# A change to a kernel

A Trainium2 kernel in Tile for eight cores. Each change is traced through the code before it is run; then its result is given, and at the end why.

## The inputs

From the reference program:

~~~python
kernel_name = 'mk_macaron_d1_jaxref_r4_912a2f'
_drawn_inputs = setup_float32
def setup_float32(seed: int=0):
    np.random.seed(seed)
    _w = jnp.asarray
    def _L0_attn_setup():
        import jax, jax.numpy as jnp
        import numpy as np
        D_MODEL = 256
        B, S = (4, 512)
        key = jax.random.key(0)
        k1, k2, k3 = jax.random.split(key, 3)
        scale = 1.0 / np.sqrt(D_MODEL)
        x = jax.random.normal(k1, (B, S, D_MODEL), dtype=jnp.float32)
        Wq = jax.random.normal(k2, (D_MODEL, D_MODEL), dtype=jnp.float32) * scale
        bq = jnp.zeros((D_MODEL,), dtype=jnp.float32)
        Wk = jax.random.normal(k3, (D_MODEL, D_MODEL), dtype=jnp.float32) * scale
        bk = jnp.zeros((D_MODEL,), dtype=jnp.float32)
        return {'x': x, 'Wq': Wq, 'bq': bq, 'Wk': Wk, 'bk': bk}
    _L0_attn_in = _L0_attn_setup()
    def _L0_ffn_setup():
        import jax, jax.numpy as jnp
        import numpy as np
        BLOCK = 16
        _GRID = jnp.array([0.0, 0.5, 1.0, 1.5, 2.0, 3.0, 4.0, 6.0], dtype=jnp.float32)
        _MID = jnp.array([0.25, 0.75, 1.25, 1.75, 2.5, 3.5, 5.0], dtype=jnp.float32)
        def fp4_quant_dequant(x):
            shape = x.shape
            xb = x.reshape(shape[:-1] + (shape[-1] // BLOCK, BLOCK))
            scale = jnp.max(jnp.abs(xb), axis=-1, keepdims=True) / 6.0
            scale = jnp.maximum(scale, jnp.float32(1e-12))
            xn = xb / scale
            idx = jnp.searchsorted(_MID, jnp.abs(xn))
            q = _GRID[idx] * jnp.sign(xn) * scale
            return q.reshape(shape)
        def fp4_linear(x, w):
            xq = fp4_quant_dequant(x)
            wq = fp4_quant_dequant(w)
            return jnp.einsum('bsk,nk->bsn', xq, wq)
        key = jax.random.key(0)
        k1, k2, k3, k4 = jax.random.split(key, 4)
        H, I = (256, 704)
        x = jax.random.normal(k1, (4, 1024, H), dtype=jnp.float32)
        w_gate = jax.random.normal(k2, (I, H), dtype=jnp.float32) * 0.02
        w_up = jax.random.normal(k3, (I, H), dtype=jnp.float32) * 0.02
        w_down = jax.random.normal(k4, (H, I), dtype=jnp.float32) * 0.02
        return {'x': x, 'w_gate': w_gate, 'w_up': w_up, 'w_down': w_down}
    _L0_ffn_in = _L0_ffn_setup()
    _d = {'L0_attn_x': _L0_attn_in['x'], 'L0_attn_Wq': _L0_attn_in['Wq'], 'L0_attn_bq': _L0_attn_in['bq'], 'L0_attn_Wk': _L0_attn_in['Wk'], 'L0_attn_bk': _L0_attn_in['bk'], 'L0_ffn_w_gate': _L0_ffn_in['w_gate'], 'L0_ffn_w_up': _L0_ffn_in['w_up'], 'L0_ffn_w_down': _L0_ffn_in['w_down']}
    _x0 = _d['L0_attn_x']
    _d['L0_attn_x'] = jax.random.normal(jax.random.fold_in(jax.random.key(0), 1), (32, 512, 256), dtype=_x0.dtype)
    del _x0
    return _d
def setup_float32(seed=0):
    import zlib
    import numpy as np
    out = dict(_drawn_inputs(seed))
    spreads = {'L0_attn_bq': (0.0, 0.8), 'L0_attn_bk': (0.0, 0.8)}
    factors = {'L0_ffn_w_gate': 2.695}
    for name, (base, spread) in spreads.items():
        noise = np.random.default_rng([zlib.crc32(name.encode()), seed]).standard_normal(out[name].shape)
        drawn = base * np.exp(spread * noise) if base else spread * noise
        out[name] = jnp.asarray(drawn.astype(out[name].dtype))
    for name, factor in factors.items():
        out[name] = (out[name] * factor).astype(out[name].dtype)
    return out
def setup_inputs():
    return {k: jnp.asarray(v).astype(jnp.bfloat16) for k, v in setup_float32(0).items()}
~~~

## The kernel

This version passes the check below.

~~~python
import concourse.bass as bass
from concourse import mybir
from concourse.masks import make_identity
dt = mybir.dt
ALU = mybir.AluOpType
AF = mybir.ActivationFunctionType
AX = mybir.AxisListType
PSUM = bass.MemoryType.PSUM
BF = dt.bfloat16
F32 = dt.float32
D = 256
FF = 704
NB = 4
NT = 4
S = 512
P14 = float(2.0 ** 14)
RND = float(1.5 * 2.0 ** 32)
EPS = 1e-5
FLOOR = 1e-12
def input_shard_spec():
    c8 = ("core_a", "core_b", "hbm")
    return {
        "L0_attn_x": (c8, None, None),
        "L0_ffn_w_gate": (("core_b", "hbm"), "core_a"),
        "L0_ffn_w_up": (("core_b", "hbm"), "core_a"),
        "L0_ffn_w_down": ("hbm", ("core_a", "core_b")),
    }
PE_COL = 0.5
START = {"PE": 2000, "ACT": 3500, "DVE": 1500, "POOL": 1900, "NET": 0, "SP": 0}
class Plan:
    def __init__(self, caps, banks):
        self.ops, self.caps, self.banks = [], caps, banks
        self.bank_of = {}
    def op(self, eng, dur, fn, r=(), w=(), use=(), prio=0.0):
        self.ops.append(dict(eng=eng, dur=dur, fn=fn, r=list(r), w=list(w), use=list(use), prio=prio, i=len(self.ops)))
    @staticmethod
    def lat(a, b):
        if a == "NET":
            return 0
        if a == b:
            return {"DVE": 65, "ACT": 150, "POOL": 90, "PE": 0}.get(a, 0)
        if a == "PE":
            return 200
        return 160
    def schedule(self):
        writers, done, users = {}, {}, {}
        for o in self.ops:
            for t in o["w"]:
                writers[t] = writers.get(t, 0) + 1
            for u in o["use"]:
                users[u] = users.get(u, 0) + 1
        for o in self.ops:
            for t in o["r"]:
                assert t in writers, t
        t_eng = dict(START)
        ends = {}
        slots = {c: [] for c in self.caps}
        holder = {}
        live = {}
        left = list(self.ops)
        order = []
        def bank_options(u):
            for opt in self.banks[u[0]]:
                t = 0
                for k in opt:
                    prev = holder.get(k)
                    if prev is not None:
                        if users[prev] > 0:
                            t = None
                            break
                        t = max(t, ends[prev])
                if t is not None:
                    yield t, opt
        def resource_time(o):
            t = 0
            for u in o["use"]:
                if u in live:
                    continue
                c = u[0]
                if c in self.banks:
                    opts = list(bank_options(u))
                    if not opts:
                        return None
                    t = max(t, min(opts)[0] + 170)
                else:
                    s = slots[c]
                    if len(s) >= self.caps[c]:
                        old = s[len(s) - self.caps[c]]
                        if users[old] > 0:
                            return None
                        t = max(t, ends[old] + 150)
            return t
        while left:
            best = None
            per = {}
            for o in left:
                rt = 0
                for t in o["r"]:
                    if writers[t] > 0:
                        rt = None
                        break
                    for (tt, e) in done[t]:
                        v = tt + self.lat(e, o["eng"])
                        if v > rt:
                            rt = v
                if rt is None:
                    continue
                q = resource_time(o)
                if q is None:
                    continue
                st = max(t_eng[o["eng"]], rt, q)
                per.setdefault(o["eng"], []).append((st, o["prio"], o["i"], o))
            assert per, [(o["eng"], o["r"], o["use"]) for o in left[:12]]
            for e, c in per.items():
                m = min(x[0] for x in c)
                x = min((x for x in c if x[0] <= m + 60), key=lambda x: (x[1], x[2]))
                if best is None or x[0] < best[0]:
                    best = x
            st, _, _, o = best
            end = st + o["dur"]
            t_eng[o["eng"]] = end
            for u in o["use"]:
                if u not in live:
                    live[u] = True
                    if u[0] in self.banks:
                        opt = min(bank_options(u), key=lambda x: (max(x[0] + 170, st), self.banks[u[0]].index(x[1])))[1]
                        for k in opt:
                            holder[k] = u
                        self.bank_of[u] = opt[0]
                    else:
                        slots[u[0]].append(u)
                users[u] -= 1
                ends[u] = max(ends.get(u, 0), end)
            for t in o["w"]:
                writers[t] -= 1
                done.setdefault(t, []).append((end, o["eng"]))
            order.append((st, o))
            left.remove(o)
        self.makespan = max(t_eng.values())
        self.busy = {e: sum(o["dur"] for _, o in order if o["eng"] == e) for e in t_eng}
        return [o for _, o in sorted(order, key=lambda x: (x[0], x[1]["i"]))]
def kernel(tc, ins, outs):
    nc = tc.nc
    x, out = ins["L0_attn_x"], outs[0]
    groups = [list(range(8))]
    V, T, P, Q = nc.vector, nc.scalar, nc.gpsimd, nc.tensor
    CAPS = {"h": 3, "sg": 3, "hy": 2, "hq": 2, "hT": 2, "xn": 2, "xq": 2, "xy": 2, "xqT": 3, "junk": 2,
            "axn": 3, "axT": 2, "qT": 2, "e": 3, "pr": 3, "pT": 2}
    BANKS = {"g": [(2, 3, 4), (5, 6, 7)], "tr": [(0,)], "dn": [(1,)], "ps": [(2,), (3,), (4,)],
             "pp": [(5,)], "pv": [(6,), (7,)], "pq": [(1,)]}
    SMALL = {"st": 16, "mv": 4, "mx44": 4, "sc44": 4, "inv44": 4, "mx8": 8, "sc8": 8, "inv8": 8, "xsf": 4, "xds": 4}
    plan = Plan(CAPS, BANKS)
    op = plan.op
    from contextlib import ExitStack
    with ExitStack() as ctx:
        const = ctx.enter_context(tc.tile_pool(name="const", bufs=1))
        big = ctx.enter_context(tc.tile_pool(name="big", bufs=1))
        small = ctx.enter_context(tc.tile_pool(name="small", bufs=6))
        psum = ctx.enter_context(tc.tile_pool(name="psum", bufs=1, space=PSUM))
        pools = {c: ctx.enter_context(tc.tile_pool(name=f"w_{c}", bufs=n)) for c, n in CAPS.items()}
        ctx.enter_context(tc.manual_schedule())
        tiles = {}
        def sb(cls, key, shape, dtype=BF):
            k = (cls, key)
            if k not in tiles:
                tiles[k] = pools[cls].tile(shape, dtype, name=cls)
            return tiles[k]
        def bank(cls, key, shape, dtype):
            k = (cls, key)
            if k not in tiles:
                tiles[k] = psum.tile(shape, dtype, name=f"{cls}_{len(tiles)}", offset=plan.bank_of[k] * 2048)
            return tiles[k]
        def sm(name, key, shape, dtype=F32):
            k = (name, key)
            if k not in tiles:
                tiles[k] = small.tile(shape, dtype, name=name, bufs=SMALL.get(name, 12))
            return tiles[k]
        wgu_raw = const.tile([88, 2, 2 * 128], BF, name="wgu_raw")
        wd_raw = const.tile([128, 176], BF, name="wd_raw")
        xin = [big.tile([128, NT, D], BF, name=f"xin{b}") for b in range(NB)]
        wqk = const.tile([128, 2, 2, D], BF, name="wqk")
        bq = const.tile([128, 2, 1], BF, name="bq")
        xv = lambda b: x[b].rearrange("(p i) d -> p i d", i=NT)
        nc.sync.dma_start(out=wgu_raw[:, 0, :], in_=ins["L0_ffn_w_gate"].rearrange("(p t) k -> p (t k)", t=2))
        nc.scalar.dma_start(out=wgu_raw[:, 1, :], in_=ins["L0_ffn_w_up"].rearrange("(p t) k -> p (t k)", t=2))
        nc.sync.dma_start(out=wd_raw[:], in_=ins["L0_ffn_w_down"].rearrange("(b j) k -> j b k", j=16))
        nc.scalar.dma_start(out=xin[0][:], in_=xv(0))
        nc.sync.dma_start(out=xin[1][:], in_=xv(1))
        nc.scalar.dma_start(out=xin[2][:], in_=xv(2))
        nc.sync.dma_start(out=xin[3][:], in_=xv(3))
        nc.sync.dma_start(out=wqk[:, 0], in_=ins["L0_attn_Wq"].rearrange("(c p) d -> p c d", p=128))
        nc.sync.dma_start(out=wqk[:, 1], in_=ins["L0_attn_Wk"].rearrange("(c p) d -> p c d", p=128))
        nc.sync.dma_start(out=bq[:], in_=ins["L0_attn_bq"].rearrange("(c p o) -> p c o", p=128, o=1))
        for nm, t in (("wgu", 2800), ("wd", 3600), ("xin0", 5200), ("xin1", 6000), ("xin2", 7000), ("xin3", 8000), ("wqk", 10000)):
            op("NET_" + nm, t, lambda: None, w=[nm])
            START["NET_" + nm] = 0
        ident = const.tile([128, 128], BF, name="ident")
        make_identity(nc, ident[:])
        mhalf = const.tile([128, NT], F32, name="mhalf")
        nc.gpsimd.memset(mhalf[:], -0.5)
        wdp = const.tile([128, 2, 64 + FF + 64], BF, name="wdp")
        nc.gpsimd.memset(wdp[:, :, 0:64], 0.0)
        nc.gpsimd.memset(wdp[:, :, 64 + FF:], 0.0)
        mine = const.tile([128, 528], BF, name="mine")
        every = const.tile([128, 8, 528], BF, name="every")
        wq_gu = const.tile([88, 512], BF, name="wq_gu")
        W = const.tile([128, 2, 2, FF], BF, name="W")
        WDa = const.tile([128, 6, D], BF, name="WDa")
        WDb = const.tile([128, 6, D], BF, name="WDb")
        A = const.tile([128, 2, D], BF, name="A")
        cvec = const.tile([128, 2], F32, name="cvec")
        wqkp = const.tile([128, 2, 2, D], BF, name="wqkp")
        x1 = [big.tile([128, NT, D], BF, name=f"x1_{b}") for b in range(NB)]
        x2c = [big.tile([128, NT, D], BF, name=f"x2c{b}") for b in range(NB)]
        ob = xin
        s1, q1, q2, mean1, nmean1 = (big.tile([128, NB, NT], F32, name=n) for n in ("s1", "q1", "q2", "mean1", "nmean1"))
        chunks = [(0, 0, 4), (1, 0, 4), (2, 0, 4), (3, 0, 2), (3, 2, 4)]
        recv = [big.tile([128, 8, (hi - lo) * D], BF, name=f"recv{k}") for k, (b, lo, hi) in enumerate(chunks)]
        coll = {}
        def open_collective(which, shared, sems):
            cm = tc.collective(replica_groups=groups, shared_outs=shared, sems=sems)
            coll[which] = (cm, cm.__enter__())
        open_collective(0, [every[:]], 1)
        def quant_weight(nm, src, n_part, G, NBK, dst, post, dep, prio):
            nblk = G * NBK
            mx, sc, inv = (const.tile([n_part, nblk], F32, name=f"{n}{nm}") for n in ("wmx", "wsc", "winv"))
            y = const.tile([n_part, nblk * 16], dt.float16, name=f"wy{nm}")
            b3 = lambda t: t.rearrange("p (b j) -> p b j", j=16)
            bc = lambda t: t.unsqueeze(2).to_broadcast([n_part, nblk, 16])
            u = y[:].bitcast(dt.uint16)
            k = lambda n: f"{n}_{nm}"
            n = nblk * 16
            op("DVE", n + 70, lambda: V.tensor_reduce(out=mx[:], in_=src.rearrange("p (b j) -> p b j", j=16), axis=AX.X,
                                                      op=ALU.max, apply_absolute_value=True), r=[dep], w=[k("mx")], prio=prio)
            op("DVE", 85, lambda: V.tensor_scalar(out=sc[:], in0=mx[:], scalar1=1.0 / 6.0, scalar2=FLOOR,
                                                  op0=ALU.mult, op1=ALU.max), r=[k("mx")], w=[k("sc")], prio=prio)
            op("DVE", 270 if nblk > 16 else 138, lambda: V.reciprocal(out=inv[:], in_=sc[:]), r=[k("sc")], w=[k("inv")], prio=prio)
            op("DVE", 80, lambda: V.tensor_scalar(out=inv[:], in0=inv[:], scalar1=1.0 / P14, scalar2=None, op0=ALU.mult),
               r=[k("inv")], w=[k("inv2")], prio=prio)
            op("POOL", 250, lambda: P.tensor_scalar(out=sc[:], in0=sc[:], scalar1=P14 * post, scalar2=None, op0=ALU.mult),
               r=[k("inv")], w=[k("sc2")], prio=prio)
            op("DVE", n + 70, lambda: V.tensor_tensor(out=b3(y[:]), in0=b3(src), in1=bc(inv[:]), op=ALU.mult),
               r=[k("inv2")], w=[k("y")], prio=prio)
            op("DVE", n // 4 + 70, lambda: V.tensor_scalar(out=u, in0=u, scalar1=255.0, scalar2=None, op0=ALU.add),
               r=[k("y")], w=[k("u1")], prio=prio)
            op("DVE", n // 4 + 70, lambda: V.tensor_scalar(out=u, in0=u, scalar1=0xFE00, scalar2=None, op0=ALU.bitwise_and),
               r=[k("u1")], w=[k("u2")], prio=prio)
            op("DVE", n + 70, lambda: V.tensor_tensor(
                out=dst.rearrange("p (g j b) -> p g b j", j=16, b=NBK),
                in0=y[:].rearrange("p (g b j) -> p g b j", j=16, b=NBK),
                in1=sc[:].rearrange("p (g b) -> p g b", b=NBK).unsqueeze(3).to_broadcast([n_part, G, NBK, 16]),
                op=ALU.mult), r=[k("u2"), k("sc2")], w=[k("wq")], prio=prio)
        quant_weight("gu", wgu_raw[:].rearrange("p g k -> p (g k)"), 88, 4, 8, wq_gu[:], 1.0, "wgu", -1000)
        quant_weight("d", wd_raw[:], 128, 1, 11, mine[:, 352:528], 0.5, "wd", -999)
        def w_transposes():
            psw = bank("tr", "psw", [128, 2, 2, 88], BF)
            for a in range(4):
                Q.transpose(psw[:, a // 2, a % 2, :], wq_gu[:, a * 128:(a + 1) * 128], ident[:88, :88])
        op("PE", 300, w_transposes, r=["wq_gu"], w=["psw"], use=[("tr", "psw")], prio=-1000)
        for gu in range(2):
            op("ACT", 220, lambda gu=gu: T.copy(
                out=mine[:, gu * 176:(gu + 1) * 176].rearrange("p (j t b) -> p t b j", t=2, b=11),
                in_=bank("tr", "psw", None, None)[:, gu].rearrange("p t (b j) -> p t b j", j=8)),
               r=["psw"], w=["mine"], use=[("tr", "psw")], prio=-1000)
        def send_weights():
            cc = coll[0][1]
            coll["inc"] = cc.remote_dma_broadcast_einops(every[:], mine[:], remote_sem=cc.sems[0], repeat="R p f -> S p R f")
        op("POOL", 100, send_weights, r=["mine", "wq_d"], w=["sent"], prio=-1000)
        def weights_arrived():
            cm, cc = coll[0]
            cc.wait_inc(cc.sems[0], coll["inc"], acquire=[every[:]])
            cm.__exit__(None, None, None)
            open_collective(1, [r[:] for r in recv], len(chunks))
        op("NET", 4500, weights_arrived, r=["sent"], w=["every"])
        for gu in range(2):
            for kk in range(2):
                op("DVE", 255, lambda gu=gu, kk=kk: V.tensor_copy(
                    out=W[:, kk, gu].rearrange("p (j r b) -> p r j b", j=16, r=4),
                    in_=every[:, 4 * kk:4 * kk + 4, gu * 176:(gu + 1) * 176].rearrange("p r (j b) -> p r j b", b=11)),
                   r=["every"], w=["W"], prio=-900)
        for h in range(2):
            op("POOL", 710, lambda h=h: P.tensor_copy(
                out=wdp[:, h, 64:64 + FF].rearrange("p (j r b) -> p r j b", j=16, r=4),
                in_=every[:, :, 352:528].rearrange("p (r h) (j b) -> p h r j b", h=2, b=11)[:, h]),
               r=["every"], w=["wdp"], prio=-900)
        for half in range(2):
            for nm, dst, off in (("a", WDa, 64), ("b", WDb, 0)):
                key = f"psd{nm}{half}"
                def tr(key=key, off=off, half=half):
                    psd = bank("tr", key, [128, 3, D], BF)
                    for q in range(3):
                        lo = off + (half * 3 + q) * 128
                        for h in range(2):
                            Q.transpose(psd[:, q, h * 128:(h + 1) * 128], wdp[:, h, lo:lo + 128], ident[:])
                op("PE", 768 * PE_COL, tr, r=["wdp"], w=[key], use=[("tr", key)], prio=-3)
                op("ACT", 691, lambda key=key, dst=dst, half=half: T.copy(
                    out=dst[:, half * 3:half * 3 + 3], in_=bank("tr", key, None, None)[:]),
                   r=[key], w=["WD"], use=[("tr", key)], prio=-3)
        for w in range(2):
            op("POOL", 2260, lambda w=w: P.tensor_copy(
                out=wqkp[:, w].rearrange("p e (c j b) -> p (e c) b j", j=16, b=8),
                in_=wqk[:, w].rearrange("p e (c b j) -> p (e c) b j", j=16, b=8)), r=["wqk", "every"], w=["wqkp"], prio=20)
        for m in range(2):
            def mm_a(m=m):
                psa = bank("dn", f"psa{m}", [128, 512], F32)
                for ec in range(2):
                    Q.matmul(psa[:, 0:D], lhsT=wqkp[:, 0, ec, m * 128:(m + 1) * 128], rhs=wqkp[:, 1, ec, :],
                             start=(ec == 0), stop=(ec == 1))
                for ec in range(2):
                    Q.matmul(psa[:, D:D + 1], lhsT=wqkp[:, 1, ec, m * 128:(m + 1) * 128], rhs=bq[:, ec, :],
                             start=(ec == 0), stop=(ec == 1))
            op("PE", 400, mm_a, r=["wqkp"], w=[f"psa{m}"], use=[("dn", f"psa{m}")], prio=35)
            def ev_a(m=m):
                psa = bank("dn", f"psa{m}", None, None)
                T.mul(out=A[:, m], in_=psa[:, 0:D], mul=1.0 / 16.0)
                T.mul(out=cvec[:, m:m + 1], in_=psa[:, D:D + 1], mul=1.0 / 16.0)
            op("ACT", 330, ev_a, r=[f"psa{m}"], w=["A"], use=[("dn", f"psa{m}")], prio=35)
        nat = lambda t: t.rearrange("p (c b j) -> p c j b", j=16, b=8)
        prm = lambda t: t.rearrange("p (c j b) -> p c j b", j=16, b=8)
        flat = lambda t: t[:].rearrange("p i d -> p (i d)")
        def rsqrt(key, r, prio):
            op("POOL", 983, lambda: P.tensor_tensor(out=sm("rstd", key, [128, NT])[:], in0=sm("ve", key, [128, NT])[:],
                                                    in1=mhalf[:], op=ALU.pow), r=[r], w=[f"rstd{key}"], prio=prio)
        def quantize(key, G, NBK, src, sc, dsc, ycls, dst, r_src, r_sc, r_dsc, w, uses, eng, prio):
            n = G * NBK * 16
            v = lambda t: t.rearrange("p (g j b) -> p g j b", j=16, b=NBK)
            bc = lambda t: t.unsqueeze(2).to_broadcast([128, G, 16, NBK])
            inv = lambda: sm(f"inv{NBK}", key, [128, G, NBK], BF)
            y = lambda: sb(ycls, key, [128, n], dt.float16)
            ru, src_use, dst_use = (ycls, key), uses[0], uses[1]
            def recip():
                with nc.allow_low_precision(reason="bf16 block scales"):
                    V.reciprocal(out=inv()[:], in_=sc()[:])
            op("DVE", G * NBK * 6.25 + 69, recip, r=[r_sc], w=[f"inv{key}"], prio=prio)
            op("DVE", n / 1.92 + 69, lambda: V.tensor_tensor(out=v(y()[:]), in0=v(src()), in1=bc(inv()[:]), op=ALU.mult),
               r=[f"inv{key}", r_src], w=[f"y{key}"], use=[ru] + src_use, prio=prio)
            def rnd():
                u = y()[:].bitcast(dt.uint16)
                V.tensor_scalar(out=u, in0=u, scalar1=RND, scalar2=-RND, op0=ALU.add, op1=ALU.add)
            op("DVE", n / 3.84 + 69, rnd, r=[f"y{key}"], w=[f"u{key}"], use=[ru], prio=prio)
            e = V if eng == "DVE" else P
            op(eng, n / 1.92 + 69 if eng == "DVE" else n * 1.95 + 75,
               lambda: e.tensor_tensor(out=v(dst()), in0=v(y()[:]), in1=bc(dsc()[:]), op=ALU.mult),
               r=[f"u{key}", r_dsc], w=[w], use=[ru] + dst_use, prio=prio)
        def blockmax(key, G, NBK, src, r, use, prio):
            op("DVE", G * NBK * 16 / 0.96 + 69, lambda: V.tensor_reduce(
                out=sm(f"mx{NBK}", key, [128, G, NBK])[:], in_=src().rearrange("p (g j b) -> p g b j", j=16, b=NBK),
                axis=AX.X, op=ALU.max, apply_absolute_value=True), r=r, w=[f"mx{key}"], use=use, prio=prio)
        def plain_scale(key, G, NBK, prio):
            op("DVE", 110, lambda: V.tensor_scalar(
                out=sm(f"sc{NBK}", key, [128, G, NBK], BF)[:], in0=sm(f"mx{NBK}", key, None)[:], scalar1=P14 / 6.0,
                scalar2=P14 * FLOOR, op0=ALU.mult, op1=ALU.max), r=[f"mx{key}"], w=[f"sc{key}"], prio=prio)
            return lambda: sm(f"sc{NBK}", key, None)
        def transposes(key, src, src_use, dcls, r, w, eng, prio):
            def tr():
                pt = bank("tr", key, [128, 2, S], BF)
                for i in range(NT):
                    for kk in range(2):
                        Q.transpose(pt[:, kk, i * 128:(i + 1) * 128], src()[:, i, kk * 128:(kk + 1) * 128], ident[:])
            op("PE", 1024 * PE_COL, tr, r=[r], w=[f"pt{key}"], use=[("tr", key)] + src_use, prio=prio)
            dst = lambda: sb(dcls, key, [128, 2, S])
            if eng == "ACT":
                op("ACT", 904, lambda: T.copy(out=dst()[:], in_=bank("tr", key, None, None)[:]),
                   r=[f"pt{key}"], w=[w], use=[("tr", key), (dcls, key)], prio=prio)
            else:
                op("DVE", 600, lambda: V.tensor_copy(out=dst()[:], in_=bank("tr", key, None, None)[:]),
                   r=[f"pt{key}"], w=[w], use=[("tr", key), (dcls, key)], prio=prio)
        def ffn1_X(b):
            prio = 20 * b - 30
            key = f"f1x{b}"
            src = xin[b]
            def stats():
                for i in range(NT):
                    V.bn_stats(out=sm("st", (b, i), [128, 6])[:], in_=src[:, i])
            def aggr():
                for i in range(NT):
                    V.bn_aggr(out=sm("mv", b, [128, NT, 2])[:, i], in_=sm("st", (b, i), None)[:])
            op("DVE", 1340, stats, r=[f"xin{b}"], w=[f"st{b}"], prio=prio)
            op("DVE", 310, aggr, r=[f"st{b}"], w=[f"mv{b}"], prio=prio)
            op("POOL", 185, lambda: P.tensor_scalar(out=sm("ve", key, [128, NT])[:], in0=sm("mv", b, None)[:, :, 1],
                                                    scalar1=EPS, scalar2=None, op0=ALU.add), r=[f"mv{b}"], w=[f"ve{key}"], prio=prio)
            rsqrt(key, f"ve{key}", prio)
            op("DVE", 73, lambda: V.scalar_tensor_tensor(
                out=sm("nmr", key, [128, NT])[:], in0=sm("mv", b, None)[:, :, 0], scalar=-1.0, in1=sm("rstd", key, None)[:],
                op0=ALU.mult, op1=ALU.mult), r=[f"rstd{key}"], w=[f"nmr{key}"], prio=prio)
            xn = lambda: sb("xn", key, [128, NT, D])
            for i in range(NT):
                s1_, s2_ = (lambda i=i: sm("rstd", key, None)[:, i:i + 1]), (lambda i=i: sm("nmr", key, None)[:, i:i + 1])
                if b < 2:
                    op("ACT", 493, lambda i=i, s1_=s1_, s2_=s2_: T.activation(
                        out=prm(xn()[:, i]), in_=nat(src[:, i]), func=AF.Identity, scale=s1_(), bias=s2_()),
                       r=[f"nmr{key}"], w=[f"xn{key}"], use=[("xn", key)], prio=prio)
                else:
                    op("POOL", 751, lambda i=i, s1_=s1_, s2_=s2_: P.tensor_scalar(
                        out=prm(xn()[:, i]), in0=nat(src[:, i]), scalar1=s1_(), scalar2=s2_(), op0=ALU.mult, op1=ALU.add),
                       r=[f"nmr{key}"], w=[f"xn{key}"], use=[("xn", key)], prio=prio)
            xq = lambda: sb("xq", key, [128, NT, D])
            blockmax(key, 8, 8, lambda: flat(xn()), [f"xn{key}"], [("xn", key)], prio)
            sc = plain_scale(key, 8, 8, prio)
            quantize(key, 8, 8, lambda: flat(xn()), sc, sc, "xy", lambda: flat(xq()), f"xn{key}", f"sc{key}", f"sc{key}",
                     f"xq{key}", ([("xn", key)], [("xq", key)]), "DVE" if b < 2 else "POOL", prio)
            transposes(key, xq, [("xq", key)], "xqT", f"xq{key}", f"xqT1_{b}", "ACT", prio)
        def ffn_pair(ph, p, base, xkey, resid, evac):
            b, pair = divmod(p, 2)
            key = f"f{ph}p{p}"
            h = lambda: sb("h", key, [128, 2, FF])
            pB, pC = base + 10 * p - 12, base + 10 * p
            Wf = W[:].rearrange("p k g f -> p k (g f)")
            for q in range(2):
                i = pair * 2 + q
                gk = ("g", f"{key}{q}")
                def mm(i=i, gk=gk):
                    g = bank(*gk, [128, 1536], F32)
                    xT = sb("xqT", xkey, None)
                    for kk in range(2):
                        for lo, hi in ((0, 512), (512, 1024), (1024, 1408)):
                            Q.matmul(g[:, lo:hi], lhsT=xT[:, kk, i * 128:(i + 1) * 128], rhs=Wf[:, kk, lo:hi],
                                     start=(kk == 0), stop=(kk == 1))
                op("PE", 2816 * PE_COL, mm, r=[f"xqT{ph}_{b}", "W"], w=[f"g{key}{q}"], use=[gk, ("xqT", xkey)], prio=pB + q)
                sg = lambda q=q: sb("sg", f"{key}{q}", [128, FF])
                op("ACT", 638 + (1300 if p == 0 and q == 0 else 0),
                   lambda gk=gk, sg=sg: T.activation(out=sg()[:], in_=bank(*gk, None, None)[:, 0:FF], func=AF.Silu),
                   r=[f"g{key}{q}"] + (["exps"] if ph == 2 else []), w=[f"sg{key}{q}"] + (["silus1"] if ph == 1 else []),
                   use=[gk, ("sg", f"{key}{q}")], prio=pB + q)
                op("DVE", 802, lambda q=q, gk=gk, sg=sg: V.tensor_tensor(
                    out=h()[:, q], in0=bank(*gk, None, None)[:, FF:2 * FF], in1=sg()[:], op=ALU.mult),
                   r=[f"g{key}{q}", f"sg{key}{q}"], w=[f"h{key}"], use=[gk, ("sg", f"{key}{q}"), ("h", key)], prio=pB + q)
            hf = lambda: h()[:].rearrange("p q f -> p (q f)")
            hq = lambda: sb("hq", key, [128, 2 * FF])
            blockmax(key, 2, 44, hf, [f"h{key}"], [("h", key)], pC)
            sc = plain_scale(key, 2, 44, pC)
            last = ph == 2 and p == 7
            quantize(key, 2, 44, hf, sc, sc, "hy", lambda: hq()[:], f"h{key}", f"sc{key}", f"sc{key}", f"hq{key}",
                     ([("h", key)], [("hq", key)]), "DVE" if last else "POOL", pC)
            hT = lambda: sb("hT", key, [128, 11, 128])
            for lo, hi in ((0, 6), (6, 11)):
                tk = ("tr", f"{key}t{lo}")
                def tr(lo=lo, hi=hi, tk=tk):
                    ht = bank(*tk, [128, 6, 128], BF)
                    for k in range(lo, hi):
                        Q.transpose(ht[:, k - lo], hq()[:, k * 128:(k + 1) * 128], ident[:])
                op("PE", (hi - lo) * 128 * PE_COL, tr, r=[f"hq{key}"], w=[f"ht{key}{lo}"], use=[tk, ("hq", key)], prio=pC + 5)
                op("ACT", (hi - lo) * 107 + 50, lambda lo=lo, hi=hi, tk=tk: T.copy(
                    out=hT()[:, lo:hi], in_=bank(*tk, None, None)[:, 0:hi - lo]),
                   r=[f"ht{key}{lo}"], w=[f"hT{key}{lo}"], use=[tk, ("hT", key)], prio=pC + 5)
            dk = ("dn", key)
            for q in range(2):
                def mm2(q=q):
                    dn = bank(*dk, [128, 2, D], F32)
                    Q.matmul(dn[:, q], lhsT=ident[:], rhs=resid(b, pair * 2 + q), start=True, stop=False)
                    WDq = WDb if q else WDa
                    for k in range(6):
                        Q.matmul(dn[:, q], lhsT=hT()[:, 5 * q + k], rhs=WDq[:, k], start=False, stop=(k == 5))
                op("PE", 7 * 256 * PE_COL, mm2, r=["WD", f"hT{key}0"] + ([f"hT{key}6"] if q else []), w=[f"dn{key}{q}"],
                   use=[dk, ("hT", key)], prio=pC + 5)
            for q in range(2):
                evac(b, pair * 2 + q, lambda q=q: bank(*dk, None, None)[:, q], f"dn{key}{q}", dk, pC + 6)
        def ffn1_evac(b, i, dn, r, dk, prio):
            op("ACT", 357, lambda: T.activation(out=x1[b][:, i], in_=dn(), func=AF.Copy, accum_out=s1[:, b, i:i + 1]),
               r=[r], w=[f"x1_{b}"], use=[dk], prio=prio)
            jk = ("junk", f"a{b}{i}")
            op("ACT", 357, lambda: T.activation(out=sb(*jk, [128, D])[:], in_=dn(), func=AF.Square, accum_out=q1[:, b, i:i + 1]),
               r=[r], w=[f"x1_{b}"], use=[dk, jk], prio=prio)
        def attn_X(b):
            prio = 80 + 10 * b - 25
            key = f"ax{b}"
            def moments():
                V.tensor_scalar(out=mean1[:, b], in0=s1[:, b], scalar1=1.0 / D, scalar2=None, op0=ALU.mult)
                V.tensor_scalar(out=nmean1[:, b], in0=s1[:, b], scalar1=-1.0 / D, scalar2=None, op0=ALU.mult)
                V.tensor_tensor(out=sm("m2", b, [128, NT])[:], in0=mean1[:, b], in1=mean1[:, b], op=ALU.mult)
                V.scalar_tensor_tensor(out=sm("ve0", b, [128, NT])[:], in0=q1[:, b], scalar=1.0 / D, in1=sm("m2", b, None)[:],
                                       op0=ALU.mult, op1=ALU.subtract)
            op("DVE", 400, moments, r=[f"x1_{b}"], w=[f"mom{b}"], prio=prio)
            op("POOL", 185, lambda: P.tensor_scalar(out=sm("ve", key, [128, NT])[:], in0=sm("ve0", b, None)[:], scalar1=0.0,
                                                    scalar2=EPS, op0=ALU.max, op1=ALU.add), r=[f"mom{b}"], w=[f"ve{key}"], prio=prio)
            rsqrt(key, f"ve{key}", prio)
            op("DVE", 73, lambda: V.tensor_tensor(out=sm("nmr", key, [128, NT])[:], in0=nmean1[:, b], in1=sm("rstd", key, None)[:],
                                                  op=ALU.mult), r=[f"rstd{key}"], w=[f"nmr{key}"], prio=prio)
            xn = lambda: sb("axn", b, [128, NT, D])
            for i in range(NT):
                op("POOL", 527, lambda i=i: P.tensor_scalar(
                    out=xn()[:, i], in0=x1[b][:, i], scalar1=sm("rstd", key, None)[:, i:i + 1],
                    scalar2=sm("nmr", key, None)[:, i:i + 1], op0=ALU.mult, op1=ALU.add),
                   r=[f"nmr{key}"], w=[f"axn{b}"], use=[("axn", b)], prio=prio)
            transposes(key, xn, [("axn", b)], "axT", f"axn{b}", f"axT{b}", "DVE", prio)
            for m in range(2):
                pk = ("pq", f"{b}{m}")
                def mm(m=m, pk=pk):
                    pq = bank(*pk, [128, S], F32)
                    for kk in range(2):
                        Q.matmul(pq[:], lhsT=A[:, kk, m * 128:(m + 1) * 128], rhs=sb("axT", key, None)[:, kk, :],
                                 start=(kk == 0), stop=(kk == 1))
                op("PE", 1024 * PE_COL, mm, r=[f"axT{b}", "A"], w=[f"pq{b}{m}"], use=[pk, ("axT", key)], prio=prio)
                op("ACT", 571, lambda m=m, pk=pk: T.activation(
                    out=sb("qT", b, [128, 2, S])[:, m], in_=bank(*pk, None, None)[:], func=AF.Identity, bias=cvec[:, m:m + 1]),
                   r=[f"pq{b}{m}"], w=[f"qT{b}"], use=[pk, ("qT", b)], prio=prio)
        def attn_tile(u):
            b, i = divmod(u, NT)
            pS, pO = 80 + 2.5 * u - 5, 80 + 2.5 * u
            sk = ("ps", u)
            def scores():
                ps = bank(*sk, [128, S], F32)
                for kk in range(2):
                    Q.matmul(ps[:], lhsT=sb("qT", b, None)[:, kk, i * 128:(i + 1) * 128],
                             rhs=sb("axT", f"ax{b}", None)[:, kk, :], start=(kk == 0), stop=(kk == 1))
            op("PE", 1024 * PE_COL, scores, r=[f"qT{b}", f"axT{b}"], w=[f"ps{u}"], use=[sk, ("qT", b), ("axT", f"ax{b}")], prio=pS)
            op("DVE", 602, lambda: V.tensor_reduce(out=sm("nm", u, [128, 1])[:], in_=bank(*sk, None, None)[:], axis=AX.X,
                                                   op=ALU.max, negate=True), r=[f"ps{u}"], w=[f"nm{u}"], use=[sk], prio=pS)
            e = lambda: sb("e", u, [128, S])
            op("ACT", 571 + (1300 if u == 0 else 0), lambda: T.activation(
                out=e()[:], in_=bank(*sk, None, None)[:], func=AF.Exp, bias=sm("nm", u, None)[:], accum_out=sm("rs", u, [128, 1])[:]),
               r=[f"nm{u}", "silus1"], w=[f"e{u}", "exps"], use=[sk, ("e", u)], prio=pS)
            op("DVE", 75, lambda: V.reciprocal(out=sm("ri", u, [128, 1])[:], in_=sm("rs", u, None)[:]), r=[f"e{u}"], w=[f"ri{u}"], prio=pS)
            pr = lambda: sb("pr", u, [128, S])
            op("POOL", 659, lambda: P.tensor_scalar(out=pr()[:], in0=e()[:], scalar1=sm("ri", u, None)[:], scalar2=-2.0 / S,
                                                    op0=ALU.mult, op1=ALU.add), r=[f"ri{u}"], w=[f"pr{u}"],
               use=[("e", u), ("pr", u)], prio=pS)
            pk, vk = ("pp", u), ("pv", u // 2)
            def tr():
                pp = bank(*pk, [128, NT, 128], BF)
                for t in range(NT):
                    Q.transpose(pp[:, t], pr()[:, t * 128:(t + 1) * 128], ident[:])
            op("PE", 512 * PE_COL, tr, r=[f"pr{u}"], w=[f"pp{u}"], use=[pk, ("pr", u)], prio=pO)
            pT = lambda: sb("pT", u, [128, NT, 128])
            op("DVE", 335, lambda: V.tensor_copy(out=pT()[:], in_=bank(*pk, None, None)[:]), r=[f"pp{u}"], w=[f"pT{u}"],
               use=[pk, ("pT", u)], prio=pO)
            def mm():
                pv = bank(*vk, [128, 2, D], F32)[:, i % 2]
                xn = sb("axn", b, None)
                Q.matmul(pv, lhsT=ident[:], rhs=xn[:, i], start=True, stop=False)
                Q.matmul(pv, lhsT=ident[:], rhs=x1[b][:, i], start=False, stop=False)
                for t in range(NT):
                    Q.matmul(pv, lhsT=pT()[:, t], rhs=xn[:, t], start=False, stop=(t == NT - 1))
            op("PE", 1536 * PE_COL, mm, r=[f"pT{u}"], w=[f"pv{u}"], use=[vk, ("pT", u), ("axn", b)], prio=pO)
            op("ACT", 357, lambda: T.activation(out=x2c[b][:, i], in_=bank(*vk, None, None)[:, i % 2], func=AF.Identity,
                                                bias=nmean1[:, b, i:i + 1]), r=[f"pv{u}"], w=[f"x2_{u}", f"x2c{b}"], use=[vk], prio=pO)
            jk = ("junk", f"b{u}")
            op("ACT", 357, lambda: T.activation(out=sb(*jk, [128, D])[:], in_=x2c[b][:, i], func=AF.Square,
                                                accum_out=q2[:, b, i:i + 1]), r=[f"x2_{u}"], w=[f"q2_{b}"], use=[jk], prio=pO + 1)
        def ffn2_X(b):
            prio = 120 + 20 * b - 30
            key = f"f2x{b}"
            op("POOL", 185, lambda: P.tensor_scalar(out=sm("ve", key, [128, NT])[:], in0=q2[:, b], scalar1=1.0 / D, scalar2=EPS,
                                                    op0=ALU.mult, op1=ALU.add), r=[f"q2_{b}"], w=[f"ve{key}"], prio=prio)
            rsqrt(key, f"ve{key}", prio)
            op("DVE", 73, lambda: V.scalar_tensor_tensor(
                out=sm("fl", key, [128, NT])[:], in0=sm("ve", key, None)[:], scalar=P14 * FLOOR, in1=sm("rstd", key, None)[:],
                op0=ALU.mult, op1=ALU.mult), r=[f"rstd{key}"], w=[f"fl{key}"], prio=prio)
            src = lambda: flat(x2c[b])
            blockmax(key, 8, 8, src, [f"x2c{b}"], [], prio)
            tok = lambda t: t[:].rearrange("p (i c) b -> p i (c b)", c=2)
            row = lambda t: t[:].unsqueeze(2).to_broadcast([128, NT, 16])
            op("DVE", 140, lambda: V.scalar_tensor_tensor(
                out=tok(sm("xsf", key, [128, 8, 8])), in0=tok(sm("mx8", key, None)), scalar=P14 / 6.0, in1=row(sm("fl", key, None)),
                op0=ALU.mult, op1=ALU.max), r=[f"mx{key}", f"fl{key}"], w=[f"xsf{key}"], prio=prio)
            op("DVE", 140, lambda: V.tensor_tensor(out=tok(sm("xds", key, [128, 8, 8], BF)), in0=tok(sm("xsf", key, None)),
                                                   in1=row(sm("rstd", key, None)), op=ALU.mult), r=[f"xsf{key}"], w=[f"xds{key}"], prio=prio)
            xq = lambda: sb("xq", key, [128, NT, D])
            quantize(key, 8, 8, src, lambda: sm("xsf", key, None), lambda: sm("xds", key, None), "xy", lambda: flat(xq()),
                     f"x2c{b}", f"xsf{key}", f"xds{key}", f"xq{key}", ([], [("xq", key)]), "POOL", prio)
            transposes(key, xq, [("xq", key)], "xqT", f"xq{key}", f"xqT2_{b}", "DVE", prio)
        def ffn2_evac(b, i, dn, r, dk, prio):
            op("ACT", 357, lambda: T.activation(
                out=ob[b][:, i].rearrange("p (c b j) -> p c b j", j=16, b=8), in_=dn().rearrange("p (c j b) -> p c b j", j=16, b=8),
                func=AF.Identity, bias=mean1[:, b, i:i + 1]), r=[r], w=[f"o{b}{i}"], use=[dk], prio=prio)
        for b in range(NB):
            ffn1_X(b)
            ffn_pair(1, 2 * b, 0, f"f1x{b}", lambda b, i: nat(xin[b][:, i]), ffn1_evac)
            ffn_pair(1, 2 * b + 1, 0, f"f1x{b}", lambda b, i: nat(xin[b][:, i]), ffn1_evac)
        for b in range(NB):
            attn_X(b)
            for i in range(NT):
                attn_tile(b * NT + i)
        for b in range(NB):
            ffn2_X(b)
            ffn_pair(2, 2 * b, 120, f"f2x{b}", lambda b, i: x2c[b][:, i], ffn2_evac)
            ffn_pair(2, 2 * b + 1, 120, f"f2x{b}", lambda b, i: x2c[b][:, i], ffn2_evac)
        outv = out.rearrange("(r b) (p i) d -> b p r i d", r=8, i=NT)
        for k, (b, lo, hi) in enumerate(chunks):
            def send(k=k, b=b, lo=lo, hi=hi):
                cc = coll[1][1]
                coll[f"inc{k}"] = cc.remote_dma_broadcast_einops(
                    recv[k][:], ob[b][:, lo:hi].rearrange("p i d -> p (i d)"), remote_sem=cc.sems[k], repeat="R p f -> S p R f")
            def store(k=k, b=b, lo=lo, hi=hi):
                cc = coll[1][1]
                cc.wait_inc(cc.sems[k], coll[f"inc{k}"], acquire=[recv[k][:]])
                nc.sync.dma_start(out=outv[b][:, :, lo:hi, :], in_=recv[k][:].rearrange("p r (i d) -> p r i d", d=D))
            op("POOL", 100, send, r=[f"o{b}{i}" for i in range(lo, hi)], w=[f"sent{k}"], prio=0)
            op("SP", 100, store, r=[f"sent{k}"], w=[f"stored{k}"], prio=300)
        for o in plan.schedule():
            o["fn"]()
        coll[1][0].__exit__(None, None, None)
        print("PLAN", plan.makespan, {e: round(v) for e, v in plan.busy.items() if not e.startswith("NET")})
~~~

## The check

Each version is built for the chip and then run in the instruction-level simulator with its race detector on. The run must end, and the outputs must be finite and agree with the reference within bounds. A version can fail by a data race, a semaphore race, a deadlock, NaN or inf, wrong values, a read of memory that it has not written, or a refusal by the build. The simulator fills memory that was never written with NaN and refuses most reads of bytes that still belong to an earlier tile. Tile gives a tile its slot at its first write; tiles of one tag take their slots in the order in which the code first writes them, while other ready work may be reordered; a deadlock over slots is found when the kernel is built.

## Change 1, to the kernel above

~~~diff
--- before.py
+++ after.py
@@ -1,5 +1,6 @@
 import concourse.bass as bass
 from concourse import mybir
+from concourse.libnrt import PhysicalAddress, get_dma_mask_from_physical, logical_to_physical_core_id
 from concourse.masks import make_identity
 dt = mybir.dt
 ALU = mybir.AluOpType
@@ -579,11 +580,20 @@
         for k, (b, lo, hi) in enumerate(chunks):
             def send(k=k, b=b, lo=lo, hi=hi):
                 cc = coll[1][1]
-                coll[f"inc{k}"] = cc.remote_dma_broadcast_einops(
-                    recv[k][:], ob[b][:, lo:hi].rearrange("p i d -> p (i d)"), remote_sem=cc.sems[k], repeat="R p f -> S p R f")
+                for arm in tc.SwitchCoreId([mybir.EngineType.Pool]):
+                    r = arm.logical % 8
+                    phys = [logical_to_physical_core_id(arm.logical - r + s, arm.node_id_4, trn_type="TRN2") for s in range(8)]
+                    masks = [get_dma_mask_from_physical(p, phys[0]) for p in phys]
+                    if r == 0:
+                        cc.wait_entry_barrier(synchronizes=[recv[k][:]])
+                        cc.wait_inc(cc.sems[k], sum(bin(m).count("1") for m in masks[1:]), acquire=[recv[k][:]])
+                    else:
+                        pa = PhysicalAddress.from_phys(phys[0])
+                        cc.remote_dma(recv[k][:, r], ob[b][:, lo:hi].rearrange("p i d -> p (i d)"), remote_sem=cc.sems[k],
+                                      pid=pa.pnc, routing_id=arm.pa.rid, dma_engine_mask=masks[r])
             def store(k=k, b=b, lo=lo, hi=hi):
                 cc = coll[1][1]
-                cc.wait_inc(cc.sems[k], coll[f"inc{k}"], acquire=[recv[k][:]])
+                V.tensor_copy(out=recv[k][:, 0], in_=ob[b][:, lo:hi].rearrange("p i d -> p (i d)"))
                 nc.sync.dma_start(out=outv[b][:, :, lo:hi, :], in_=recv[k][:].rearrange("p r (i d) -> p r i d", d=D))
             op("POOL", 100, send, r=[f"o{b}{i}" for i in range(lo, hi)], w=[f"sent{k}"], prio=0)
             op("SP", 100, store, r=[f"sent{k}"], w=[f"stored{k}"], prio=300)
~~~

### Trace

1. The diff, hunk by hunk.
 - Import: adds `PhysicalAddress`, `get_dma_mask_from_physical` and `logical_to_physical_core_id`.
 - `send`: the broadcast of `ob[b][:, lo:hi]` into `recv[k][:]` becomes a switch over core ids on Pool. The `r == 0` arm has `wait_entry_barrier` and `wait_inc` on `cc.sems[k]`. The other arms have one `remote_dma` into `recv[k][:, r]` on `phys[0]`.
 - `store`: its `wait_inc` goes. `V.tensor_copy` writes `recv[k][:, 0]` from `ob`. The DMA of all of `recv[k][:]` to `outv[b]` stays.
 - No PSUM bank, tag, pool size or tile shape changes.

2. Shapes and operands. `recv[k]` is [128, 8, (hi-lo)*256] bf16. For k=0 (0, 0, 4), `recv[0][:, r]` is [128, 1024] and `ob[0][:, 0:4]` flattened is [128, 1024]. For k=3 (3, 0, 2) and k=4 (3, 2, 4) both sides are [128, 512]. The copy is bf16 SBUF to bf16 SBUF on the Vector engine, with one input. These operands are legal, and no tile grows.

3. Semaphore counts. Is the wait on core 0 met by exactly what is sent? For each k, seven senders r=1..7 each issue one `remote_dma` with `dma_engine_mask=masks[r]`, where `masks[r]` comes from `get_dma_mask_from_physical(phys[r], phys[0])`. Core 0 waits for `sum(bin(m).count("1") for m in masks[1:])`, the set bits of the same seven masks. If each engine in a mask posts one increment, every increment is needed and none is left over. The Trainium skill's DMA page says that each participating engine posts its own increment after its data; it does not give the count for this remote call. Each chunk has its own semaphore, k=0..4, and `open_collective(1, ..., len(chunks))` supplies five, so a later chunk cannot fill an earlier count.

4. Blocking on Pool. Pool on core 0 now stops inside `send` until the other seven cores have sent chunk k. Can those cores be waiting on core 0? After the weights exchange, their work for chunk k uses only local inputs, `every` and `W`. They need an entry barrier from core 0. Core 0 opens collective 1 in `weights_arrived`, before any `send`; its own `cc.wait_entry_barrier(synchronizes=[recv[k][:]])` precedes the wait for data. Chunk 0 on core 0 is reached after its own `o00..o03`, which depend on no sender. For k=4 the pattern is the same. Pool work placed behind an early wait on core 0 is delayed, not needed by a peer's send of the same chunk. No cycle appears.

5. Order on core 0 between remote writes, copy and store. Remote writes fill `recv[k][:, 1..7]`. The local copy fills `recv[k][:, 0]`, which is disjoint. The Pool wait carries `acquire=[recv[k][:]]`, an access to the whole tile, and `store` is emitted after `send` because it reads `sent{k}`. The copy and the output DMA overlap that tile, so their dependencies follow the acquire and then the copy. The removed `wait_inc` in `store` is thus replaced, for core 0, by the one in the `r == 0` arm. Core 0's output has all eight slots in order, since sender r lands in index r.

6. Source lifetime. `ob = xin`, and `xin[b]` is read as `resid` in the first FFN, while `ffn2_evac` writes `ob[b][:, i]` later. Nothing rewrites `ob[b]` after the final evacuation, so a remote DMA that reads it late still finds the right bytes. The new Vector copy also only reads it. This is no hazard.

7. The other seven cores. `store` is outside the switch, so each core executes both lines. Take core 3, k=0. Its `send` arm is `else`: it issues `remote_dma(recv[0][:, 3], ...)` with `pid=pa.pnc` of `phys[0]`, so the bytes land in core 0's `recv[0]`, not in core 3's. No sender anywhere targets core 3, because every sender uses `phys[0]`.

8. What does core 3 then read? `V.tensor_copy(out=recv[k][:, 0], ...)` fills slot 0 of core 3's own `recv[0]`. The next line reads `recv[k][:]`, slots 0 to 7. Who writes slots 1 to 7 on core 3? Before, `remote_dma_broadcast_einops` from every core filled them. Searching the printed code for `recv`: the allocation, `open_collective(1, [r[:] for r in recv], ...)`, `send` and `store`. There is no memset and no other writer. Seven eighths of the tile is unwritten on that core.

9. Could those bytes hold something harmless? `recv` comes from the `big` pool with `bufs=1`, one tile per name, so no earlier tile is shown to use the slot. The simulator fills never-written memory with NaN. For k=0 each partition of core 3 reads 7*1024 never-written elements. For k=3 it is 7*512.

10. Where do they go? `outv[b][:, :, lo:hi, :]` covers all r=0..7 of the output, so cores 1 to 7 put unwritten bytes in rows r=1..7. In row group r=0 they put their own result instead of core 0's, which is finite but wrong. For core 7, k=4, the same holds: its own result goes to group 0 and unwritten bytes to groups 1 to 7.

11. Is there a guard that limits the store to core 0? The line `nc.sync.dma_start(out=outv[b][:, :, lo:hi, :], ...)` has none, and there is no output sharding spec in the code. Which cores' outputs are compared is not printed. If only core 0's output counts and the read itself is not policed, the version would pass, since steps 3 to 6 found core 0 complete. The passing code's replication to all eight cores suggests that every copy of `out` was meant to be full, but it does not prove it.

12. Weighing. The counts, the barrier placement and core 0's ordering close. The fault is the full-tile store on seven cores after the data path to them was removed. It is met on every schedule, at chunk 0's store first. The read of never-written `recv[0][:, 1:8]` comes before the NaN it leaves in the output and before the wrong group 0 values are compared. The forecast is a read of unwritten memory, with real room for a pass if only core 0 is examined.

Verdict before the run: it reads memory that it has not written, or goes out of bounds (chance of passing: 36 in 100).

### Result

The version read memory that it had not written, or went out of bounds.

~~~text
concourse.bass_interp.WorkerFailure: Worker process crashed during simulation: 6 (exit code 1), 7 (exit code 1), 8 (exit code 1)
Worker 6 raised RuntimeError: Attempt to read data for sbuf tensor recv0_206 (id: 39) accessed memory that's partially uninitialized
(The other workers' errors are in this exception's `raised`, and on stderr.)
~~~

## Trying a fix

Steps 7 to 9 and 11 found it: on cores 1 to 7 the unguarded `store` reads all of `recv[0]`, the message's `recv0_206`, though only slot 0 is written. Workers 6, 7 and 8 crashed. Only core 0 holds a complete tile to store.

~~~diff
--- before.py
+++ after.py
@@ -595,5 +595,7 @@
                 cc = coll[1][1]
                 V.tensor_copy(out=recv[k][:, 0], in_=ob[b][:, lo:hi].rearrange("p i d -> p (i d)"))
-                nc.sync.dma_start(out=outv[b][:, :, lo:hi, :], in_=recv[k][:].rearrange("p r (i d) -> p r i d", d=D))
+                for arm in tc.SwitchCoreId([mybir.EngineType.SP]):
+                    if arm.logical % 8 == 0:
+                        nc.sync.dma_start(out=outv[b][:, :, lo:hi, :], in_=recv[k][:].rearrange("p r (i d) -> p r i d", d=D))
             op("POOL", 100, send, r=[f"o{b}{i}" for i in range(lo, hi)], w=[f"sent{k}"], prio=0)
             op("SP", 100, store, r=[f"sent{k}"], w=[f"stored{k}"], prio=300)
~~~

The five full-tile stores now run only where `r == 0`, after that core's announced counts and its local copy. Cores 1 to 7 no longer read slots 1 to 7. The main risk is that the check compares `out` on every core, where seven would now be unwritten. A smaller one is the second switch, on SP with empty arms, or a count problem that the first error hid. Chance of passing: 56 in 100.

The patched version passed the check.

The run confirms that the unguarded read was the fault, and that the second switch and the counts pass; it was not run on a chip. The patch cures the read and keeps the gather to core 0. It gives up any store of `out` on the other seven cores, and the pass does not prove that their outputs may stay unwritten. Their `V.tensor_copy` into slot 0 now feeds nothing; it would need a guard too, and the printed one switches only SP.

## Why change 1 failed

The rule that decides the case is that every byte a store reads on a core must first be written in that core's own copy of the tile, by that core or by a remote write. It comes from the check's text and the message; the missing writer comes from the code. In the earlier kernel the broadcast filled all eight slots on every core, and `wait_inc` with `acquire=[recv[k][:]]` held the read.

The check shown is the simulator's. By the code, a chip would store whatever bytes those slots hold in seven cores' outputs (not run). Whether that harms depends on whether those outputs count, which is not printed.

The trace in hindsight. The forecast was right, and by the real cause. Steps 7 and 8 decided it.

Step 4 is false in "Pool on core 0 now stops inside `send`", and so in its delay of Pool work "behind an early wait": by default `wait_inc` executes nothing and holds no engine; later accesses of the `acquire=` buffers wait. Its finding of no cycle stands. Step 5's "Pool wait" has the same error; the ordering through `acquire=[recv[k][:]]` holds.

Step 3's one increment per engine rested on a guess; the patched version's pass bears out the count. Step 11's doubt whether the read is policed is settled: it is. Which outputs are compared is not printed, though the patched version passed while the other seven cores store nothing.

To carry over. When a broadcast to all cores becomes a gather to one core, list for each core who writes every slot of the receive tile, and check that no core reads a slot that nothing writes there.
